# A change to a kernel

A Trainium2 kernel in Tile. Each change is traced through the code before it is run; then its result is given, and at the end why.

## The inputs

From the reference program:

~~~python
kernel_name = 'mk_gnn_preln_d4_gnn_r32_9e9c52'
~~~

The reference program's inputs, by name, type and shape:

~~~text
x: float32 [3125, 32]
src: int32 [103125]
dst: int32 [103125]
edge_attr_2: float32 [103125, 2]
edge_attr_3: float32 [103125, 3]
L0_gnn_w: float32 [4, 32, 32]
L0_gnn_fc_w: float32 [1, 64]
L0_gnn_fc_b: float32 [1]
L0_gnn_bias: float32 [32]
L1_gnn_W1_l: float32 [32, 64]
L1_gnn_b1: float32 [64]
L1_gnn_W1_r: float32 [32, 64]
L1_gnn_W2_l: float32 [64, 32]
L1_gnn_b2: float32 [32]
L1_gnn_W2_r: float32 [64, 32]
L2_gnn_g: float32 [32, 96]
L2_gnn_mu: float32 [3, 2]
L2_gnn_sigma: float32 [3, 2]
L2_gnn_root: float32 [32, 32]
L2_gnn_bias: float32 [32]
L3_gnn_stn1_w: float32 [125, 1, 64]
L3_gnn_stn1_b: float32 [64]
L3_gnn_stn2_w: float32 [125, 64, 64]
L3_gnn_stn2_b: float32 [64]
L3_gnn_stn3_w: float32 [64, 64]
L3_gnn_stn3_b: float32 [64]
L3_gnn_stn4_w: float32 [64, 3]
L3_gnn_stn4_b: float32 [3]
L3_gnn_conv_w: float32 [125, 32, 32]
L3_gnn_conv_b: float32 [32]
~~~

## The kernel

This version passes the check below. Parts that the changes do not touch are left out, as marked.

~~~python
from contextlib import ExitStack
import concourse.bass as bass
import concourse.tile as tile
from concourse import mybir
from concourse._compat import with_exitstack
from concourse.masks import make_identity
F32 = mybir.dt.float32
BF = mybir.dt.bfloat16
I32 = mybir.dt.int32
I16 = mybir.dt.int16
AF = mybir.ActivationFunctionType
OP = mybir.AluOpType
AX = mybir.AxisListType
PSUM = bass.MemoryType.PSUM
DRAM = bass.MemoryType.DRAM
P = 128
BIG = 1e30
BLK = 26
# ... lines 19 to 21 left out
KS = 5
K3 = KS**3
PAIRROWS = KS + 2
@with_exitstack
def kernel_body(ctx: ExitStack, tc: tile.TileContext, a: dict, out: bass.AP):
# ... lines 27 to 29 left out
    E = src.shape[0]
    NCH = -(-N // P)
    NPAD = NCH * P
    NCOL = (N // 64 + 1) * 64
# ... lines 34 to 38 left out
    const = ctx.enter_context(tc.tile_pool(name="const", bufs=1))
    dram = ctx.enter_context(tc.tile_pool(name="dram", bufs=1, space=DRAM))
# ... lines 41 to 78 left out
    def row_vector(name, width, start=0):
# ... lines 80 to 132 left out
        at = cf * P * P * k
# ... lines 134 to 138 left out
        rest = (E - nfull * P) * k
# ... lines 140 to 145 left out
    with tc.tile_pool(name="prep", bufs=2) as prep, tc.tile_pool(name="prep_ps", bufs=4, space=PSUM) as pps:
# ... lines 147 to 165 left out
                ps = pps.tile([P, P], F32, name="tps")
# ... lines 167 to 186 left out
                    ps = pps.tile([P, P], F32, name="tps")
# ... lines 188 to 216 left out
    def transposed(v, width, pool, ps_pool, name="vT"):
        vt = pool.tile([width, NPAD], F32, name=name)
        for c0 in range(0, NCH, 4):
# ... lines 220 to 227 left out
        for c0 in range(0, NCH, per):
# ... lines 229 to 235 left out
    def scatter(name, key, rows, per_tile, loads, dst_tile, width):
        with ExitStack() as st:
            work = st.enter_context(tc.tile_pool(name=f"{name}_w", bufs=3))
# ... lines 239 to 241 left out
            acc = psa.tile([P, banks * 512], F32, name="acc")
            for t0, n in blocks:
                ctx_b = loads(t0, n) if loads else None
                for t in range(t0, t0 + n):
                    lhs = per_tile(t, t - t0, ctx_b)
                    oh = work.tile([P, NCOL], BF, name="oh")
# ... lines 248 to 359 left out
    def spline_table(vt, w_ap, fin, fout, name):
        table = dram.tile([NPAD * K3, fout], F32, name=f"{name}_z")
        view = table.rearrange("(c p k) f -> c p (k f)", p=P, k=K3)
        width = K3 * fout
        with tc.tile_pool(name=f"{name}_zw", bufs=1) as wp, tc.tile_pool(name=f"{name}_zo", bufs=2) as zp, \
                tc.tile_pool(name=f"{name}_zps", bufs=6, space=PSUM) as zps:
# ... lines 366 to 407 left out
    with tc.tile_pool(name="l0", bufs=1) as l0:
        a_src = l0.tile([P, HEADS, NCH], F32, name="a_src")
        a_dst = l0.tile([P, HEADS, NCH], F32, name="a_dst")
        with tc.tile_pool(name="l0n", bufs=1) as pool, tc.tile_pool(name="l0n_ps", bufs=2, space=PSUM) as ps_pool:
# ... lines 412 to 427 left out
        with tc.tile_pool(name="mx", bufs=2) as pool, tc.tile_pool(name="mx_y", bufs=1, space=PSUM) as psy, \
                tc.tile_pool(name="mx_v", bufs=2, space=PSUM) as psv, \
                tc.tile_pool(name="mx_o", bufs=1, space=PSUM) as pso:
            for t0, n in blocks:
# ... lines 432 to 436 left out
                mx = pool.tile([P, BLK, HEADS], F32, name="mx")
# ... lines 438 to 457 left out
                first = pool.tile([P, BLK], F32, name="first")
# ... lines 459 to 467 left out
                for k0 in range(0, n, 2):
# ... lines 469 to 478 left out
                    for k in range(2):
                        new = pool.tile([P, HEADS, NCH], F32, name="new")
# ... lines 481 to 494 left out
        with tc.tile_pool(name="den_ps", bufs=1, space=PSUM) as psd:
# ... lines 496 to 527 left out
        with tc.tile_pool(name="l0m", bufs=3) as pool:
# ... lines 529 to 547 left out
        with tc.tile_pool(name=f"{name}_g", bufs=8) as pool:
# ... lines 549 to 561 left out
    with tc.tile_pool(name="l1", bufs=1) as l1:
        with tc.tile_pool(name="l1n", bufs=1) as pool:
# ... lines 564 to 572 left out
        with tc.tile_pool(name="l1m", bufs=1) as pool, tc.tile_pool(name="l1m_ps", bufs=2, space=PSUM) as ps_pool:
# ... lines 574 to 585 left out
    with tc.tile_pool(name="l2", bufs=1) as l2:
# ... lines 587 to 593 left out
        with tc.tile_pool(name="l2g", bufs=2) as pool:
# ... lines 595 to 603 left out
        with tc.tile_pool(name="l2n", bufs=1) as pool, tc.tile_pool(name="l2n_ps", bufs=2, space=PSUM) as ps_pool:
# ... lines 605 to 610 left out
        with tc.tile_pool(name="l2m", bufs=3) as pool:
# ... lines 612 to 633 left out
    w8 = spline.tile([P, T, 4, 2], F32, name="w8")
    base = spline.tile([P, 2, T], I32, name="base")
    hid3 = node.tile([P, NCH, HID], F32, name="hid3")
    with tc.tile_pool(name="s1", bufs=2) as pool, tc.tile_pool(name="s1_t", bufs=3, space=PSUM) as pst, \
# ... lines 638 to 689 left out
        with tc.tile_pool(name=f"s1l{i}", bufs=2) as pool:
            scatter(f"s1s{i}", "src", 3 * C, from_stage, staged_loader(pool, staged[i]),
                    hid3[:, :, i * C : (i + 1) * C], C)
    with tc.tile_pool(name="s1e", bufs=1) as pool, tc.tile_pool(name="s1e_ps", bufs=2, space=PSUM) as ps_pool:
# ... lines 694 to 696 left out
    with tc.tile_pool(name="s2", bufs=3) as pool:
# ... lines 698 to 711 left out
    with tc.tile_pool(name="s2l", bufs=2) as pool:
        scatter("s2s1", "src", 3 * C, from_stage, staged_loader(pool, staged2), hid3[:, :, C:], C)
    tabs = node.tile([P, 3, 3 * NCH], BF, name="tab_t")
    with tc.tile_pool(name="s3", bufs=1) as pool, tc.tile_pool(name="s3_ps", bufs=2, space=PSUM) as ps_pool:
# ... lines 716 to 721 left out
        tt = pool.tile([P, NCH, 3], F32, name="tt")
# ... lines 723 to 738 left out
    with tc.tile_pool(name="s4n", bufs=1) as pool, tc.tile_pool(name="s4n_ps", bufs=2, space=PSUM) as ps_pool:
# ... lines 740 to 742 left out
    with tc.tile_pool(name="s4", bufs=3) as pool:
        def conv(t, k, _):
# ... lines 745 to 756 left out
NAR = 17
ROW = NAR + K3 + 1
# ... lines 759 to 764 left out
class Places:
    def __init__(self, n_nodes, n_edges):
        self.n, self.nch = n_nodes, -(-n_nodes // P)
        self.regular = self.nch - 1
        rest = n_edges - n_nodes
        self.size = [min(P, n_nodes - s * P) for s in range(self.nch)]
        self.rate = [rest / n_nodes * z / n_nodes for z in self.size]
        self.per_edge = [rest / n_edges * z / n_nodes for z in self.size]
        self.tiles, self.full = [], []
        for s in range(self.nch):
            mean = self.rate[s] * n_nodes
            self.tiles.append(-(-round(mean + self.size[s] + 4 * mean**0.5) // P))
            self.full.append(int(mean + self.size[s] - SIGMAS * mean**0.5 - NEAR) // P)
        self.total = sum(self.tiles)
        self.tail = self.regular * self.tiles[0]
        self.chunks, self.needs = [], []
        for s in range(self.nch):
            off = []
            for n in range(n_nodes):
                even = self.rate[s] * (n + 0.5)
                at = even + min(max(n + 0.5 - s * P, 0.0), self.size[s])
                dev = (NEAR**2 + SIGMAS**2 * even) ** 0.5 + 2.0
                off.append((at - dev, at + dev))
            mine, need = [], []
            for k in range(self.tiles[s]):
                hit = [n for n in range(n_nodes) if off[n][0] <= k * P + P - 1 and off[n][1] >= k * P]
                mine.append((hit[0] // P, hit[-1] // P) if hit else mine[-1])
                e = ((k + 1) * P + 2) / self.per_edge[s]
                while e < n_edges and self.per_edge[s] * e - (NEAR**2 + SIGMAS**2 * self.per_edge[s] * e) ** 0.5 <= (k + 1) * P + 2:
                    e += P
                need.append(min(-(-n_edges // P), int(e) // P + 1))
            self.chunks.append(mine)
            self.needs.append(need)
        self.units = [Unit(self, [(s, k) for s in range(self.regular)]) for k in range(self.tiles[0])]
        step = 3
        for k in range(0, self.tiles[-1], step):
# ... lines 801 to 808 stand in the diff
        self.groups = self.regular_groups + [Group([u]) for u in self.units if u.t0 >= self.tail]
        self.groups.sort(key=lambda g: (g.need, g.hi, g.t0))
        for s in range(self.regular):
            spans = [(min(w[0] for w in g.windows_of(s)), max(w[1] for w in g.windows_of(s))) for g in self.regular_groups]
            for i, g in enumerate(self.regular_groups):
                had = max([h for _, h in spans[:i]], default=-1)
                later = min([l for l, _ in spans[i + 1 :]], default=self.nch)
                g.columns[s] = [(c, c <= had, c < later) for c in range(spans[i][0], spans[i][1] + 1)]
                assert max(had, spans[i][1]) - later < LIVE
    def tile(self, s, k):
        return k * self.regular + s if s < self.regular else self.tail + k
class Unit:
    def __init__(self, pl, tiles):
        self.tiles = tiles
        self.n = len(tiles)
        self.t0 = pl.tile(*tiles[0])
        self.need = max(pl.needs[s][k] for s, k in tiles)
        self.windows = [pl.chunks[s][k] for s, k in tiles]
        self.lo, self.hi = min(w[0] for w in self.windows), max(w[1] for w in self.windows)
class Group:
    def __init__(self, units):
# ... lines 830 to 832 left out
        self.need = max(u.need for u in units)
# ... lines 834 to 836 left out
        for u in units:
            for i, (s, k) in enumerate(u.tiles):
                self.sources.setdefault(s, []).append(u.t0 + i)
    def windows_of(self, s):
        return [u.windows[i] for u in self.units for i, (q, k) in enumerate(u.tiles) if q == s]
def places_of_edges(tc, a, pl, tr, fields_d, slot_d):
    nc = tc.nc
    E = a["src"].shape[0]
    N, nch, NT, S = pl.n, pl.nch, pl.total, pl.regular
    G = -(-tr // P)
    W = G * P
    H = tr // 2
    small = dict(allow_small_or_imprecise_dtypes=True)
    last = E - (tr - 1) * P
    assert 0 < last <= P and tr % 2 == 0 and H <= 512 < tr <= 1024
    with tc.tile_pool(name="bk", bufs=1) as pool:
        raw = {}
        for name, k, dt in (("src", 1, I32), ("dst", 1, I32), ("edge_attr_3", 3, F32), ("edge_attr_2", 2, F32)):
            t = raw[name] = pool.tile([P, G, P * k], dt, name=f"raw_{name}")
            nc.vector.memset(t[:, G - 1, :], 31 * P if dt is I32 else 0.0)
            off = a[name].offset
            def part(g, n, w):
                return bass.AP(tensor=a[name].tensor, offset=off + g * P * P * k, ap=[[P * k, n], [1, w]])
            q = nc.sync if k == 1 else nc.scalar
            q.dma_start(t[:, : G - 1, :], bass.AP(tensor=a[name].tensor, offset=off,
                                                  ap=[[P * k, P], [P * P * k, G - 1], [1, P * k]]))
            rest = tr - 1 - (G - 1) * P
            q.dma_start(t[:rest, G - 1, :], part(G - 1, rest, P * k))
# ... lines 865 to 888 left out
        ones = pool.tile([P, tr], F32, name="b_ones")
# ... lines 890 to 896 left out
        with tc.tile_pool(name="bk_r", bufs=1) as rp, tc.tile_pool(name="bk_tp", bufs=3, space=PSUM) as tps:
# ... lines 898 to 912 left out
            at = turned(lambda g: hi_r[:, g, :])
# ... lines 914 to 922 left out
            for d in range(2):
                at = turned(lambda g: raw["edge_attr_2"][:, g, :].rearrange("p (e d) -> p d e", d=2)[:, d, :])
# ... lines 925 to 930 left out
        before = [pool.tile([nch, tr], BF, name=f"b_before{i}") for i in range(2)]
        with tc.tile_pool(name="bk_ct", bufs=1, space=PSUM) as cps:
# ... lines 933 to 945 left out
        with tc.tile_pool(name="bk_rk", bufs=3, space=PSUM) as rps:
            for s in range(nch):
                rk = rps.tile([P, 2, 512], F32, name="b_rk")
                for i in range(2):
                    cols = slice(i * H, (i + 1) * H)
# ... lines 951 to 975 left out
        nc.vector.tensor_scalar(none, none, float(pl.tiles[0]), None, op0=OP.is_ge)
# ... lines 977 to 981 left out
        slot = pool.tile([P, tr], I32, name="b_slot")
# ... lines 983 to 1023 left out
        with tc.tile_pool(name="bk_fl", bufs=1, space=PSUM) as fps:
# ... lines 1025 to 1052 left out
def tile_gnn_places(ctx: ExitStack, tc: tile.TileContext, a: dict, out: bass.AP, pl, fields_d, slot_d):
# ... lines 1054 to 1056 left out
    NCH = pl.nch
    NPAD = NCH * P
    NT = pl.total
    KMAX = max(pl.tiles)
    S = pl.regular
    E = a["src"].shape[0]
# ... lines 1063 to 1065 left out
    F16 = mybir.dt.float16
    const = ctx.enter_context(tc.tile_pool(name="f_const", bufs=1))
    node = ctx.enter_context(tc.tile_pool(name="f_node", bufs=1))
    dram = ctx.enter_context(tc.tile_pool(name="f_dram", bufs=1, space=DRAM))
# ... lines 1070 to 1078 left out
    nc.gpsimd.iota(iota_n, pattern=[[1, NPAD]], base=0, channel_multiplier=0)
    node_of = const.tile([P, NCH], F32, name="node_of")
    nc.gpsimd.iota(node_of, pattern=[[P, NCH]], base=0, channel_multiplier=1, **small)
    big = const.tile([P, 1], F32, name="big")
    nc.vector.memset(big, BIG)
    ident_h = const.tile([P, P], F16, name="ident_h")
# ... lines 1085 to 1112 left out
    ws1 = const.tile([K3, HID], F32, name="ws1")
# ... lines 1114 to 1131 left out
    tab = dram.tile([P * NT, ROW], F32, name="tab")
    narrow_d = {g.t0: dram.tile([P, NAR * g.n], F32, name=f"narrow_d{g.t0}") for g in pl.groups}
    group_of = {u.t0: g for g in pl.groups for u in g.units}
# ... lines 1135 to 1140 stand in the diff
        nc.vector.tensor_sub(tmp, m, parts[0])
        nc.scalar.copy(parts[1], tmp)
        nc.vector.tensor_sub(parts[2], tmp, parts[1])
    def norm_relu(dst_tile, v, pool):
        mean = pool.tile([P, NCH], F32, name="ln_mean")
        nc.vector.tensor_reduce(mean, v, AX.X, OP.add)
# ... lines 1147 to 1152 left out
        nc.vector.tensor_reduce(var, sq, AX.X, OP.add)
# ... lines 1154 to 1164 left out
    def transposed(v, width, pool, ps_pool, name="vT"):
        vt = pool.tile([width, NPAD], F32, name=name)
        for c0 in range(0, NCH, 4):
# ... lines 1168 to 1171 left out
            nc.scalar.copy(vt[:, c0 * P : (c0 + n) * P], ps[:, : n * P])
# ... lines 1173 to 1175 left out
        for c0 in range(0, NCH, per):
# ... lines 1177 to 1188 left out
    def target_onehot(dst_tile, t, window):
        lo, hi = window
        w = (hi - lo + 1) * P
        nc.vector.tensor_scalar(dst_tile[:, :w], iota_n[:, lo * P : lo * P + w], ends[:, 1, t : t + 1], None, op0=OP.is_equal)
    def pieces(window, size):
        lo, hi = window
        at, end = lo * P, (hi + 1) * P
        while at < end:
            w = min(end, (at // size + 1) * size) - at
            yield at // size, at % size, w, at - lo * P
            at += w
    def bank_ends(windows, size):
        got = {}
        for t, w in enumerate(windows):
            for b, *_ in pieces(w, size):
                got.setdefault(b, [t, t])[1] = t
        return got
    def field(u, f, n):
        g = group_of[u.t0]
        return narrow_d[g.t0].rearrange("p (f t) -> p f t", f=NAR)[:, f : f + n, u.t0 - g.t0 : u.t0 - g.t0 + u.n]
# ... lines 1209 to 1219 left out
    def spline_weights(pool, name, ap, fin, fout):
        groups, rows = P // fin, 512 // fout
        banks = -(-K3 // rows)
        wk = pool.tile([P, -(-banks // groups), rows, fout], F32, name=name)
        for b in range(banks):
            g, n = b % groups, min(rows, K3 - b * rows)
# ... lines 1226 to 1228 left out
    def spline_rows(c, vt, wk, fin, fout, table, zp, zps, side, first_slot):
        view = table.rearrange("(c p i r) f -> c i p (r f)", p=P, i=KS - 1, r=KS * KS)
        groups, rows = P // fin, 512 // fout
        Q = KS * KS
        slabs = {}
        for k0 in range(0, K3, side * rows):
            ps = zps.tile([P, side * rows, fout], F32, name="z_ps")
            top = min(k0 + side * rows, K3)
            for k in range(k0, top, rows):
                b, n = k // rows, min(rows, K3 - k)
# ... lines 1239 to 1244 left out
            while k < top:
# ... lines 1246 to 1248 left out
                if i < KS - 1:
                    if i not in slabs:
                        slabs[i] = zp.tile([P, Q, 2, fout], F32, name="slab")
                    first_slot(slabs[i][:, r0 : r0 + n, 0, :], ps[:, k - k0 : end - k0, :])
# ... lines 1253 to 1259 stand in the diff
    s12 = ctx.enter_context(ExitStack())
    once12 = s12.enter_context(tc.tile_pool(name="s12", bufs=1))
    sums = once12.tile([P, NCH, K3 + 1], F32, name="sums")
    hsum = once12.tile([P, NCH, HID], F32, name="hsum")
    cst = ctx.enter_context(ExitStack())
    with tc.using_default_side("right"):
        carry = cst.enter_context(tc.tile_pool(name="cn_c", bufs=1)).tile([P, S, LIVE, P], F16, name="carry")
        cn_a = cst.enter_context(tc.tile_pool(name="cn", bufs=2))
    def pieces_from(window, lo, size):
        return pieces((window[0] - lo, window[1] - lo), size)
    BANK = 4 * P
    def count_edges(g, s, oh, cps, tps):
        cols = g.columns[s]
        lo, width = cols[0][0], len(cols)
        cn = cps.tile([P, 2, BANK], F32, name="cn0")
        tiles = [(u.t0 + i, u.windows[i]) for u in g.units for i, (q, k) in enumerate(u.tiles) if q == s]
        spans = {}
        for i, (t, w) in enumerate(tiles):
            for b, *_ in pieces_from(w, lo, BANK):
                spans.setdefault(b, [i, i])[1] = i
        for i, (t, w) in enumerate(tiles):
            od = cn_a.tile([P, 9 * P], BF, name="od3", bufs=4)
            target_onehot(od, t, w)
# ... lines 1283 to 1288 stand in the diff
        ended = 0
        k = 0
        while k < width:
            c, had, final = cols[k]
            m = k
            while m < width and cols[m][1:] == (had, final) and (m == k or not (had or not final) or cols[m][0] % LIVE):
                m += 1
            new = cf[:, k * P : m * P]
# ... lines 1297 to 1303 stand in the diff
                ended = m
# ... lines 1305 to 1313 stand in the diff
            nc.tensor.transpose(tp[:, i * P : (i + 1) * P], a_s[:, i * P : (i + 1) * P], ident_h)
        nc.scalar.copy(a_t[:, : n * P], tp[:, : n * P])
        nc.sync.dma_start(at_d[lo : lo + n, :, s * P : (s + 1) * P].rearrange("d p i -> p d i"),
                          a_t[:, : n * P].rearrange("p (d i) -> p d i", i=P))
    SB = 3
    assert S % SB == 0
    GK = max(len(g.units) for g in pl.groups)
    GT = max(g.n for g in pl.groups)
    with tc.tile_pool(name="ed", bufs=1) as once, tc.tile_pool(name="ed_pay", bufs=3) as pays, \
            tc.tile_pool(name="ed_s", bufs=2) as small_p, tc.tile_pool(name="s1", bufs=2) as pool, \
            tc.tile_pool(name="s1_acc", bufs=2, space=PSUM) as psa, tc.tile_pool(name="s1_ps", bufs=1, space=PSUM) as pst, \
# ... lines 1325 to 1333 stand in the diff
        for t0, t1 in ((pl.full[0] * S, pl.tail), (pl.tail + pl.full[-1], NT)):
            for t in range(t0, t1, EM):
                n = min(EM, t1 - t)
                nc.scalar.dma_start(tabv[:, t : t + n, :], empty[:, :n, :])
        def put_edges(t0):
            n = BLK
            at = small_p.tile([P, 8, BLK], F32, name="flds", bufs=3)
            nc.sync.dma_start(at, fields_d.rearrange("p (f t) -> p f t", f=8)[:, :, t0 : t0 + n])
            pay = pays.tile([P, BLK, ROW], F32, name="pay")
# ... lines 1343 to 1349 stand in the diff
            for k in range(KS):
                if k < KS - 1:
                    nc.vector.scalar_tensor_tensor(w15[:, :, k, :], cell, float(k), hat[:, :, 0, :],
# ... lines 1353 to 1360 left out
            nc.vector.tensor_mul(w25, w15[:, 0, :, None, :].to_broadcast([P, KS, KS, n]),
                                 w15[:, 1, None, :, :].to_broadcast([P, KS, KS, n]))
            nc.vector.tensor_mul(
# ... lines 1364 to 1370 stand in the diff
                    in_=pay[:, k, :], in_offset=None, bounds_check=P * NT - 1, oob_is_err=False)
                tc.declare_no_dep(put.ins, group="rows", reason="rows of different edges")
                tc.declare_no_dep(put.ins, group="units", reason="rows of tiles that are not complete yet")
                tc.add_to_no_dep_group("rows", put.ins)
# ... lines 1375 to 1380 stand in the diff
            if ns == SB:
                src = tabv[:, t0 : t0 + g.n, :].rearrange("e (k s) f -> e k (s f)", s=S)[:, :, s0 * ROW : (s0 + ns) * ROW]
                mine = tt[:, :m, :, :]
                into = mine.rearrange("p k s f -> p k (s f)")
                spread = lambda v: v.rearrange("p f (k s) -> p f k s", s=S)[:, :, :, s0 : s0 + ns]
            else:
                src = tabv[:, t0 : t0 + m, :].rearrange("e k f -> e (k f)")
                into = tt.rearrange("p k s f -> p (k s f)")[:, : m * ROW]
                mine = into.rearrange("p (k s f) -> p k s f", s=1, f=ROW)
# ... lines 1390 to 1392 left out
            for late in range(g.need, put, BLK):
                tc.declare_no_dep(got.ins, group=f"rows{late}", reason="rows of tiles that come later")
# ... lines 1395 to 1397 left out
            nv = spread(nar[:, :, : g.n])
            for k in range(m):
                nc.scalar.copy(nv[:, :, k, :].rearrange("p f s -> p s f"), mine[:, k, :, :NAR])
            for i in range(ns):
                s = g.units[0].tiles[s0 + i][0] if ns == SB else S
                oh = pool.tile([P, GK, P], F32, name="oh1")
                onehots(oh, iota_f, low[:, 0, :, i], m)
# ... lines 1405 to 1423 stand in the diff
            else:
                yield from add_tiles(g, nar, n, 0, 1)
            nc.sync.dma_start(narrow_d[g.t0].rearrange("p (f t) -> p f t", f=NAR), nar[:, :, :n])
            table_rows(pool, g.t0, n, nar[:, 8, :n], GT)
            for q0 in range(0, n, P):
                q = min(P, n - q0)
                lt = pst.tile([P, 2, P], F32, name="lt")
                for i, (row_d, dt) in enumerate(((lorow_d, BF), (dstrow_d, I16))):
                    nc.tensor.transpose(lt[:q, i, :], ends[:, i, g.t0 + q0 : g.t0 + q0 + q], ident)
                    lr = pool.tile([P, P], dt, name=f"lr{i}")
                    nc.scalar.copy(lr[:q], lt[:q, i, :])
                    nc.sync.dma_start(row_d[g.t0 + q0 : g.t0 + q0 + q], lr[:q])
            yield
        LAG = 2
        todo = [[g.need + LAG * BLK, (S if g.t0 < pl.tail else 1) + 1, group_steps(g)] for g in pl.groups]
        while put < tr:
            put_edges(put)
            put += BLK
            left = sum(n for at, n, _ in todo if at <= put)
            coming = min([at for at, *_ in todo if at > put], default=tr)
            quota = -(-left // max(1, (min(coming, tr) - put) // BLK))
            while quota and todo and todo[0][0] <= put:
                next(todo[0][2], None)
                todo[0][1] -= 1
                quota -= 1
# ... lines 1449 to 1460 stand in the diff
            step = tiles[1] - tiles[0]
            onehots(oh, iota_f, ends[:, 0, tiles[0] : tiles[-1] + 1 : step], n)
            acc = psa.tile([P, 8 * fout], F32, name="acc")
            for i, t in enumerate(tiles):
                g = gp.tile([P, RUN * 2 * fout], F32, name="g")
                nc.gpsimd.indirect_dma_start(
                    out=g, out_offset=None, in_=table[:rows], in_offset=bass.IndirectOffsetOnAxis(ap=base[:, t : t + 1], axis=0),
                    bounds_check=rows - RUN, oob_is_err=False)
# ... lines 1469 to 1484 stand in the diff
    def ready(groups, c):
        return [g for g in groups if g.hi == c]
    l0s = ctx.enter_context(ExitStack())
    l0s_right = {}
    def node_steps():
        with tc.tile_pool(name="cl", bufs=1, side="right") as pool, tc.tile_pool(name="cl_ps", bufs=1, space=PSUM, side="right") as cps, \
                tc.tile_pool(name="cl_t", bufs=1, space=PSUM, side="right") as tps:
            for g in pl.regular_groups:
                if not g.counted:
                    for s in range(S):
# ... lines 1495 to 1501 stand in the diff
            onehots(oh, iota_b, low_ends(0, s, 0, n), n)
            for c0 in range(0, NCH, 8):
                c1 = min(c0 + 7, NCH - 1)
                mine = [(t, (max(lo, c0), min(hi, c1))) for t, (lo, hi) in enumerate(pl.chunks[s]) if lo <= c1 and hi >= c0]
                spans = {}
                for t, w in mine:
                    for b, *_ in pieces_from(w, c0, BANK):
                        spans.setdefault(b, [t, t])[1] = t
                cn = cps.tile([P, 2, BANK], F32, name="cn0")
                for t, window in mine:
                    od = cn_a.tile([P, 9 * P], BF, name="od3", bufs=4)
                    target_onehot(od, pl.tile(s, t), window)
                    for b, at, w, f in pieces_from(window, c0, BANK):
                        nc.tensor.matmul(cn[:, b, at : at + w], oh[:, t, :], od[:, f : f + w],
                                         start=(t == spans[b][0]), stop=(t == spans[b][1]), skip_group_check=True)
# ... lines 1517 to 1524 stand in the diff
        hx = l0.tile([P, NCH, C + 1], F32, name="hx")
        nd8 = l0.tile([P, NCH, 2 * HEADS], F32, name="nd8")
        ht = l0.tile([C, NPAD], F32, name="ht0")
        vec = l0.tile([C, 2 * HEADS], F32, name="vec")
        wx = l0.tile([C + 1, HEADS, C + 1], F32, name="wx")
        with tc.tile_pool(name="l0n", bufs=1, side="right") as pool, tc.tile_pool(name="l0n_ps", bufs=1, space=PSUM, side="right") as ps_pool:
# ... lines 1531 to 1536 left out
            for o in range(2):
                nc.vector.tensor_mul(wv, w0, fc_w[:C, None, o * C : (o + 1) * C].to_broadcast([C, HEADS, C]))
                nc.vector.tensor_reduce(vec[:, o * HEADS : (o + 1) * HEADS], wv, AX.X, OP.add)
# ... lines 1540 to 1545 left out
        halves = [(0, 13), (13, NCH - 13)]
        thirds = [(0, 9), (9, 8), (17, NCH - 17)]
        top = l0.tile([P, 3, NCH, HEADS], F32, name="top")
# ... lines 1549 to 1555 stand in the diff
                nc.vector.tensor_copy(vrep, vec[:, HEADS:, None].to_broadcast([C, HEADS, P]))
                for hd in range(HEADS):
                    for i in range(4):
                        ps = ps_pool.tile([P, 512], F32, name="ad_ps")
                        nc.tensor.matmul(ps[:, :q], vrep[:, hd, :], ht[:, c0 * P + i * q : c0 * P + (i + 1) * q],
# ... lines 1561 to 1570 stand in the diff
                                                       top[:, j, s, hd : hd + 1])
                    yield 5.5
        l0s_right.update(l0=l0, hx=hx, nd8=nd8, wx=wx, top=top)
    steps = node_steps()
    owed = [0.0]
    def beside(us):
        owed[0] += us
        while owed[0] > 0.0:
# ... lines 1579 to 1588 stand in the diff
            nc.any.memset(g, 0.0)
        first = set()
        for c in range(NCH):
            rd = rdeg_src[:, c : c + 1]
            nc.vector.tensor_scalar(rd, sums[:, c, K3:], 1.0, None, op0=OP.max)
            nc.vector.reciprocal(rd, rd)
            ps = pst.tile([P, 512], F32, name="ps")
            nc.tensor.transpose(ps[:K3, :P], sums[:, c, :K3], ident)
            bts = pool.tile([K3, P], F32, name="bts")
            nc.scalar.copy(bts, ps[:K3, :P])
# ... lines 1599 to 1605 left out
            nc.scalar.copy(hts, ps[:, 256 : 256 + P])
            spline_rows(c, hts, wk, HID, HID, z2, zp, zps, 1, nc.scalar.copy)
            beside(4.0)
            for grp in ready(pl.groups, c):
                w8 = pool.tile([P, 8, GT], F32, name="w8")
                nc.sync.dma_start(w8[:, :, : grp.n], narrow_d[grp.t0].rearrange("p (f t) -> p f t", f=NAR)[:, 9:17, :])
                def w8_of(t):
                    return w8.rearrange("p (j c) t -> p j c t", c=4)[:, :, :, t - grp.t0, None]
                summed_rows(grp, HID, z2, w8_of, hsum, first, pool, gp, pp, psa, beside)
    with tc.tile_pool(name="s2t", bufs=1) as late, tc.tile_pool(name="s2u", bufs=2) as pool, \
            tc.tile_pool(name="s2t_ps", bufs=1, space=PSUM) as pst:
        nc.vector.tensor_mul(hsum, hsum, rdeg_src[:, :, None].to_broadcast([P, NCH, HID]))
        nc.vector.tensor_add(hsum, hsum, stn2_b[:, None, :].to_broadcast([P, NCH, HID]))
        elu(hsum, late, [P, NCH, HID])
        hid3 = late.tile([P, NCH, HID], F32, name="hid3")
        for c0 in range(0, NCH, 2):
            n = min(2, NCH - c0)
            ps = pst.tile([P, 512], F32, name="ps")
# ... lines 1624 to 1626 left out
            nc.scalar.copy(hts[:, : n * P], ps[:HID, : n * P])
# ... lines 1628 to 1631 left out
        elu(hid3, late, [P, NCH, HID])
        t3 = late.tile([P, NCH, 3], F32, name="t3")
        for c0 in range(0, NCH, 2):
            n = min(2, NCH - c0)
            ps = pst.tile([P, 512], F32, name="ps")
# ... lines 1637 to 1639 left out
            nc.scalar.copy(hts[:, : n * P], ps[:HID, : n * P])
# ... lines 1641 to 1652 left out
    for _ in steps:
        pass
    with tc.using_default_side("right"):
        if True:
# ... lines 1657 to 1684 left out
            for j, (c0, n) in enumerate(halves):
                w = n * P
                q = w // 4
                with tc.tile_pool(name=f"at{j}", bufs=2) as pool, tc.tile_pool(name=f"at{j}_ps", bufs=1, space=PSUM) as psa, \
                        tc.tile_pool(name=f"at{j}_o", bufs=1, space=PSUM) as pso:
                    for hd in range(HEADS):
# ... lines 1691 to 1696 left out
                        acc = psa.tile([C + 1, 4, 512], F32, name="acc0")
                        for d in range(NCH):
                            cnt = pool.tile([P, w], F16, name="cnt")
# ... lines 1700 to 1727 left out
        NB = NCH // PB
        WP = 3 * C + 1
        def mean_rows(name, v, counted):
            with tc.tile_pool(name=name, bufs=1) as once, tc.tile_pool(name=f"{name}_a", bufs=3) as pool, \
                    tc.tile_pool(name=f"{name}_ps", bufs=1, space=PSUM) as psa:
# ... lines 1733 to 1736 left out
                acc = psa.tile([P, NB, 512], F32, name="acc_m")
                for s in range(NCH):
                    cnt = pool.tile([P, NPAD], F16, name="cnt")
# ... lines 1740 to 1750 left out
        with tc.tile_pool(name="l1", bufs=1) as l1:
# ... lines 1752 to 1773 left out
        with tc.tile_pool(name="l2", bufs=1) as l2:
# ... lines 1775 to 1788 left out
            with tc.tile_pool(name="l2m", bufs=1) as pool, tc.tile_pool(name="l2w", bufs=2) as work, \
                    tc.tile_pool(name="l2_g", bufs=2, space=PSUM) as psg, tc.tile_pool(name="l2_acc", bufs=1, space=PSUM) as psa:
                spans = bank_ends([w for u in pl.units for w in u.windows], BANK)
                banks, at_tile = {}, 0
                for u in pl.units:
# ... lines 1794 to 1798 left out
                    for t0 in range(0, n, 5):
                        m = min(5, n - t0)
                        ps = psg.tile([P, 5, 3, C], F32, name="g_ps")
                        for t in range(m):
                            at = on[:, (t0 + t) * P : (t0 + t + 1) * P]
# ... lines 1804 to 1838 left out
    w8 = w8n.tile([P, 8, NT], F32, name="w8n")
    GN = max(g.n for g in pl.groups)
    with tc.tile_pool(name="np", bufs=1) as pool, tc.tile_pool(name="np2", bufs=2) as work, \
            tc.tile_pool(name="np_ps", bufs=1, space=PSUM) as ps_pool:
        for grp in pl.groups:
# ... lines 1844 to 1846 left out
            for u in grp.units:
                n, at = u.n, u.t0 - grp.t0
# ... lines 1849 to 1859 left out
                for i, (lo, hi) in enumerate(u.windows):
                    for d in range(lo, hi + 1):
                        nc.tensor.matmul(ps[1][:, i, :], ohd[d][:, i * P : (i + 1) * P], tparts[:, d, :],
                                         start=(d == lo), stop=(d == hi))
                for i in range(2):
                    nc.vector.tensor_reduce(te[i][:, :, at : at + n].rearrange("p d t -> p t d"),
                                            ps[i][:, :n, :].rearrange("p t (k d) -> p t d k", d=3), AX.X, OP.add)
# ... lines 1867 to 1875 left out
    z3 = dram.tile([NPAD * ZR, 2 * C], F32, name="z3")
    RG = P // C
    with tc.tile_pool(name="s4n", bufs=1) as once, tc.tile_pool(name="s4", bufs=2) as pool, tc.tile_pool(name="s4z", bufs=4) as zp, \
            tc.tile_pool(name="s4g", bufs=2 * GB) as gp, tc.tile_pool(name="s4p", bufs=3) as pp, \
            tc.tile_pool(name="s4n_ps", bufs=1, space=PSUM) as pst, tc.tile_pool(name="s4_z", bufs=2, space=PSUM) as zps, \
            tc.tile_pool(name="s4_acc", bufs=2, space=PSUM) as psa:
        wk = spline_weights(once, "wk3", a["L3_gnn_conv_w"], C, C)
        osum = once.tile([P, NCH, C], F32, name="osum")
        for i in range(2 * GB):
            g = gp.tile([P, RUN * 2 * C], F32, name="g")
            nc.any.memset(g, 0.0)
        norm_relu(h, xs, once)
        first = set()
        for c in range(NCH):
            h4 = pool.tile([P, RG, C], F32, name="h4")
            nc.vector.tensor_copy(h4, h[:, c, None, :].to_broadcast([P, RG, C]))
            ps = pst.tile([P, P], F32, name="tr3")
            nc.tensor.transpose(ps, h4.rearrange("p g f -> p (g f)"), ident)
            ht = pool.tile([P, P], F32, name="ht3")
            nc.scalar.copy(ht, ps)
            spline_rows(c, ht, wk, C, C, z3, zp, zps, 2, nc.vector.tensor_copy)
            for grp in ready(pl.groups, c):
                summed_rows(grp, C, z3, lambda t: w8.rearrange("p (j c) t -> p j c t", c=4)[:, :, :, t, None],
                            osum, first, pool, gp, pp, psa)
# ... lines 1900 to 1906 left out
def tile_gnn(ctx: ExitStack, tc: tile.TileContext, a: dict, out: bass.AP):
    N, E = a["x"].shape[0], a["src"].shape[0]
# ... lines 1909 to 1911 left out
    dram = ctx.enter_context(tc.tile_pool(name="g_dram", bufs=1, space=DRAM))
    fields_d = dram.tile([P, 8 * tr], F32, name="fields_d")
    slot_d = dram.tile([P, tr], I32, name="slot_d")
# ... lines 1915 to 1922 stand in the diff
    "L2_gnn_mu", "L2_gnn_sigma", "L2_gnn_root", "L2_gnn_bias", "L3_gnn_stn1_w", "L3_gnn_stn1_b",
    "L3_gnn_stn2_w", "L3_gnn_stn2_b", "L3_gnn_stn3_w", "L3_gnn_stn3_b", "L3_gnn_stn4_w", "L3_gnn_stn4_b",
    "L3_gnn_conv_w", "L3_gnn_conv_b",
# ... lines 1926 to 1943 left out
~~~

## The check

Each version is built for the chip and then run in the instruction-level simulator with its race detector on. The run must end, and the outputs must be finite and agree with the reference within bounds. A version can fail by a data race, a semaphore race, a deadlock, NaN or inf, wrong values, a read of memory that it has not written, or a refusal by the build. The simulator fills memory that was never written with NaN and refuses most reads of bytes that still belong to an earlier tile. Tile gives a tile its slot at its first write; tiles of one tag take their slots in the order in which the code first writes them, while other ready work may be reordered; a deadlock over slots is found when the kernel is built. The race detector takes semaphore waits and drains, with what follows from them, as order. Queue order serves between TensorE's matmuls and transposes, except in the row-tile case below; on another engine it does not order a compute instruction's write after an earlier compute instruction's read, whatever the distance. It also counts as data races, when nothing orders them, two engines on one PSUM bank and 32-partition quadrant, reads included; two matmuls from different row tiles of one tiling mode into one bank and quadrant; and two Pool instructions in which different Q7 cores both read or both write the same 16 partitions, the cores being counted from each operand's start partition. A wait on an engine's compute instruction covers its earlier compute instructions. Most reads of SBUF or PSUM bytes last written under another tensor's name are refused, padding included.

## Change 1, to the kernel above

~~~diff
--- before.py
+++ after.py
@@ -801,8 +801,7 @@
             self.units.append(Unit(self, [(self.regular, i) for i in range(k, min(k + step, self.tiles[-1]))]))
         self.units.sort(key=lambda u: (u.need, u.hi, u.t0))
         reg = [u for u in self.units if u.t0 < self.tail]
-        late = next(i for i, u in enumerate(reg) if u.need == reg[-1].need)
-        cuts = [0, 2] + list(range(5, late - 2, 5)) + [late, len(reg)]
+        cuts = [0, 2] + list(range(5, len(reg) - 9, 5)) + [len(reg) - 7, len(reg) - 3, len(reg)]
         self.regular_groups = [Group(reg[a:b]) for a, b in zip(cuts, cuts[1:])]
         for g in self.regular_groups:
             g.counted = g.need + 3 * BLK <= -(-n_edges // P)
@@ -1135,6 +1134,7 @@
     lorow_d = dram.tile([NT, P], BF, name="lorow_d")
     dstrow_d = dram.tile([NT, P], I16, name="dstrow_d")
     as_d = [dram.tile([P, NPAD], F16, name=f"as_d{s}") for s in range(NCH)]
+    off_d = [dram.tile([P, NPAD], BF, name=f"off_d{s}") for s in range(NCH)]
     at_d = dram.tile([NCH, P, NPAD], F16, name="at_d")
     def split(parts, m, tmp):
         nc.scalar.copy(parts[0], m)
@@ -1253,7 +1253,7 @@
                 if i:
                     nc.scalar.copy(slabs[i - 1][:, r0 : r0 + n, 1, :], ps[:, k - k0 : end - k0, :])
                     if r0 + n == Q:
-                        nc.sync.dma_start(view[c, i - 1], slabs.pop(i - 1).rearrange("p r i f -> p (r i f)"))
+                        nc.scalar.dma_start(view[c, i - 1], slabs.pop(i - 1).rearrange("p r i f -> p (r i f)"))
                 k = end
     z2 = dram.tile([NPAD * ZR, 2 * HID], F32, name="z2")
     tabv = tab.rearrange("(e t) f -> e t f", t=NT)
@@ -1283,6 +1283,11 @@
             for b, at, n, f in pieces_from(w, lo, BANK):
                 nc.tensor.matmul(cn[:, b, at : at + n], oh[:, i, :], od[:, f : f + n],
                                  start=(i == spans[b][0]), stop=(i == spans[b][1]), skip_group_check=True)
+        def finish():
+            add_counts(s, cols, cn, tps)
+        return finish
+    def add_counts(s, cols, cn, tps):
+        lo, width = cols[0][0], len(cols)
         a_s = cn_a.tile([P, 8 * P], F16, name="a_s")
         cf = cn.rearrange("p b c -> p (b c)")
         flat = carry[:, s].rearrange("p c i -> p (c i)")
@@ -1297,7 +1302,7 @@
             old = flat[:, c % LIVE * P : (c % LIVE + m - k) * P]
             to = a_s[:, k * P : m * P] if final else old
             if had:
-                nc.vector.tensor_add(to, new, old)
+                tc.keep_in_program_order(nc.vector.tensor_add(to, new, old))
             else:
                 nc.scalar.copy(to, new)
             if final:
@@ -1305,9 +1310,12 @@
             k = m
         if not ended:
             return
-        nc.sync.dma_start(as_d[s][:, lo * P : (lo + ended) * P], a_s[:, : ended * P])
-        turn_counts(s, lo, ended, a_s, tps)
-    def turn_counts(s, lo, n, a_s, tps):
+        counts_out(s, lo, ended, a_s, tps)
+    def counts_out(s, lo, n, a_s, tps):
+        nc.sync.dma_start(as_d[s][:, lo * P : (lo + n) * P], a_s[:, : n * P])
+        off = cn_a.tile([P, 8 * P], BF, name="a_off", bufs=1)
+        nc.scalar.activation(off[:, : n * P], a_s[:, : n * P], AF.Relu, bias=big, scale=-BIG)
+        nc.sync.dma_start(off_d[s][:, lo * P : (lo + n) * P], off[:, : n * P])
         a_t = cn_a.tile([P, 8 * P], F16, name="a_t")
         tp = tps.tile([P, 8 * P], F16, name="cn1")
         for i in range(n):
@@ -1325,9 +1333,7 @@
             tc.tile_pool(name="s1_cn", bufs=2, space=PSUM) as cps, tc.tile_pool(name="s1_ct", bufs=1, space=PSUM) as tps:
         slot = once.tile([P, tr], I32, name="slot")
         nc.sync.dma_start(slot, slot_d)
-        ones = once.tile([P, BLK], F32, name="ones")
-        nc.vector.memset(ones, 1.0)
-        EM = 6
+        EM = 5
         empty = once.tile([P, EM, ROW], F32, name="empty")
         nc.gpsimd.memset(empty, 0.0)
         nc.gpsimd.memset(empty[:, :, :2], -1.0)
@@ -1343,7 +1349,7 @@
             pos = small_p.tile([P, 3, BLK], F32, name="pos")
             nc.vector.tensor_scalar(pos, at[:, 5:8], float(KS - 1), None, op0=OP.mult)
             cell, hat = cells(nc, small_p, pos, n)
-            nc.scalar.copy(pay[:, :, 0:8].rearrange("p t f -> p f t"), at)
+            nc.vector.tensor_copy(pay[:, :, 0:8].rearrange("p t f -> p f t"), at)
             corner_weights(nc, small_p, cell, hat, n, pay[:, :, 9:17].rearrange("p t (c i) -> p c i t", i=2), pay[:, :, 8])
             w15 = small_p.tile([P, 3, KS, BLK], F32, name="w15")
             tmp = small_p.tile([P, 3, BLK], F32, name="w15_t")
@@ -1364,7 +1370,7 @@
                 pay[:, :, NAR : NAR + K3].rearrange("p t (i k) -> p i k t", k=KS),
                 w25.rearrange("p i j t -> p (i j) t")[:, :, None, :].to_broadcast([P, KS * KS, KS, n]),
                 w15[:, 2, None, :, :].to_broadcast([P, KS * KS, KS, n]))
-            nc.scalar.copy(pay[:, :, ROW - 1 :], ones[:, :n, None])
+            nc.vector.memset(pay[:, :, ROW - 1 :], 1.0)
             for k in range(n):
                 put = nc.gpsimd.indirect_dma_start(
                     out=tab, out_offset=bass.IndirectOffsetOnAxis(ap=slot[:, t0 + k : t0 + k + 1], axis=0),
@@ -1375,6 +1381,19 @@
                 tc.add_to_no_dep_group(f"rows{t0}", put.ins)
         summed = set()
         put = 0
+        def finish_sums(s, acc, counts):
+            if s in summed:
+                tc.keep_in_program_order(nc.vector.tensor_add(sums[:, s, :], sums[:, s, :], acc[:, : K3 + 1]))
+            else:
+                summed.add(s)
+                nc.scalar.copy(sums[:, s, :], acc[:, : K3 + 1])
+            if counts:
+                counts()
+        open_steps = []
+        def behind(finish):
+            open_steps.append(finish)
+            if len(open_steps) > 1:
+                open_steps.pop(0)()
         def add_tiles(g, nar, m, s0, ns):
             t0, off = g.t0, s0 if ns == SB else 0
             tt = pool.tile([P, GK, SB, ROW], F32, name="tt")
@@ -1405,19 +1424,16 @@
                 acc = psa.tile([P, 512], F32, name="acc1")
                 for k in range(m):
                     nc.tensor.matmul(acc[:, : K3 + 1], oh[:, k, :], mine[:, k, i, NAR:], start=(k == 0), stop=(k == m - 1))
-                if s in summed:
-                    nc.vector.tensor_add(sums[:, s, :], sums[:, s, :], acc[:, : K3 + 1])
-                else:
-                    summed.add(s)
-                    nc.scalar.copy(sums[:, s, :], acc[:, : K3 + 1])
+                counts = None
                 if g.counted:
                     ohb = cn_a.tile([P, GK, P], BF, name="oh3")
                     nc.scalar.copy(ohb[:, :m], oh[:, :m])
-                    count_edges(g, s, ohb, cps, tps)
+                    counts = count_edges(g, s, ohb, cps, tps)
+                behind(lambda s=s, acc=acc, counts=counts: finish_sums(s, acc, counts))
                 yield
         def group_steps(g):
             n = g.n
-            nar = pool.tile([P, NAR, GT], F32, name="nar", bufs=1)
+            nar = pool.tile([P, NAR, GT], F32, name="nar", bufs=2)
             if g.t0 < pl.tail:
                 for s0 in range(0, S, SB):
                     yield from add_tiles(g, nar, len(g.units), s0, SB)
@@ -1449,12 +1465,25 @@
                 if not todo[0][1]:
                     for _ in todo.pop(0)[2]:
                         pass
-        for *_, steps in todo:
-            for _ in steps:
-                pass
+        while todo:
+            for item in list(todo):
+                if next(item[2], todo) is todo:
+                    todo.remove(item)
+        for finish in open_steps:
+            finish()
         assert put == tr
     def summed_rows(grp, fout, table, w8_of, total, first, pool, gp, pp, psa, beside=None):
         rows = (grp.hi + 1) * P * ZR
+        last = []
+        def add_up(s, acc):
+            v = acc.rearrange("p (c f) -> p f c", c=8)
+            if s not in first:
+                first.add(s)
+                tc.keep_in_program_order(nc.vector.tensor_reduce(total[:, s, :], v, AX.X, OP.add))
+            else:
+                part_sum = pool.tile([P, fout], F32, name="part_sum")
+                tc.keep_in_program_order(nc.vector.tensor_reduce(part_sum, v, AX.X, OP.add))
+                nc.vector.tensor_add(total[:, s, :], total[:, s, :], part_sum)
         for s, tiles in grp.sources.items():
             n = len(tiles)
             oh = pool.tile([P, GK, P], F32, name="oh2")
@@ -1469,16 +1498,13 @@
                 prod = pp.tile([P, 2, 4, fout], F32, name="prod")
                 nc.vector.tensor_mul(prod, corners(g, fout), w8_of(t).to_broadcast([P, 2, 4, fout]))
                 nc.tensor.matmul(acc, oh[:, i, :], prod.rearrange("p j c f -> p (j c f)"), start=(i == 0), stop=(i == n - 1))
-            v = acc.rearrange("p (c f) -> p f c", c=8)
-            if s not in first:
-                first.add(s)
-                nc.vector.tensor_reduce(total[:, s, :], v, AX.X, OP.add)
-            else:
-                part_sum = pool.tile([P, fout], F32, name="part_sum")
-                nc.vector.tensor_reduce(part_sum, v, AX.X, OP.add)
-                nc.vector.tensor_add(total[:, s, :], total[:, s, :], part_sum)
+                if last and i == min(2, n - 1):
+                    add_up(*last.pop())
+            last.append((s, acc))
             if beside:
                 beside(0.8 * n)
+        for q, t in last:
+            add_up(q, t)
     def corners(g, fout):
         ap = [list(d) for d in g.ap]
         return bass.AP(tensor=g.tensor, offset=g.offset, ap=[ap[0], [KS * 2 * fout, 2], [fout, 4], [1, fout]])
@@ -1495,7 +1521,7 @@
                         m = len(g.units)
                         oh = pool.tile([P, GK, P], BF, name="oh4", bufs=2)
                         onehots(oh, iota_b, low_ends(0, s, g.units[0].tiles[s][1], m), m)
-                        count_edges(g, s, oh, cps, tps)
+                        count_edges(g, s, oh, cps, tps)()
                         yield 3.5
             s, n = S, pl.tiles[-1]
             oh = pool.tile([P, n, P], BF, name="oh5", bufs=1)
@@ -1517,8 +1543,7 @@
                 w = (c1 + 1 - c0) * P
                 a_s = cn_a.tile([P, 8 * P], F16, name="a_s")
                 nc.scalar.copy(a_s[:, :w], cn.rearrange("p b c -> p (b c)")[:, :w])
-                nc.sync.dma_start(as_d[s][:, c0 * P : c0 * P + w], a_s[:, :w])
-                turn_counts(s, c0, c1 + 1 - c0, a_s, tps)
+                counts_out(s, c0, c1 + 1 - c0, a_s, tps)
                 yield 4.0
         cst.close()
         l0 = l0s.enter_context(tc.tile_pool(name="l0", bufs=1, side="right"))
@@ -1549,7 +1574,7 @@
         for j, (c0, n) in enumerate(thirds):
             w = n * P
             q = w // 4
-            with tc.tile_pool(name=f"mx{j}", bufs=2, side="right") as pool, tc.tile_pool(name=f"mx{j}c", bufs=1, side="right") as once, \
+            with tc.tile_pool(name=f"mx{j}", bufs=4, side="right") as pool, tc.tile_pool(name=f"mx{j}c", bufs=1, side="right") as once, \
                     tc.tile_pool(name=f"mx{j}_ps", bufs=2, space=PSUM, side="right") as ps_pool:
                 adr = once.tile([P, HEADS, w], F32, name="adr")
                 vrep = once.tile([C, HEADS, P], F32, name="vrep")
@@ -1561,10 +1586,8 @@
                                          start=True, stop=True)
                         nc.scalar.copy(adr[:, hd, i * q : (i + 1) * q], ps[:, :q])
                 for s in range(NCH):
-                    cnt = pool.tile([P, w], F16, name="cnt")
-                    nc.sync.dma_start(cnt, as_d[s][:, c0 * P : c0 * P + w])
-                    off = pool.tile([P, w], F32, name="off")
-                    nc.scalar.activation(off, cnt, AF.Relu, bias=big, scale=-BIG)
+                    off = pool.tile([P, w], BF, name="off")
+                    nc.sync.dma_start(off, off_d[s][:, c0 * P : c0 * P + w])
                     junk = pool.tile([P, w], F32, name="junk", bufs=1)
                     for hd in range(HEADS):
                         nc.vector.tensor_tensor_reduce(junk, adr[:, hd, :], off, 1.0, -BIG, OP.subtract, OP.max,
@@ -1579,10 +1602,12 @@
             took = next(steps, None)
             owed[0] -= 1e9 if took is None else took
     GB = 6
-    with tc.tile_pool(name="s2c", bufs=1) as once, tc.tile_pool(name="s2", bufs=2) as pool, \
-            tc.tile_pool(name="s2z", bufs=3) as zp, tc.tile_pool(name="s2g", bufs=GB) as gp, \
-            tc.tile_pool(name="s2p", bufs=3) as pp, tc.tile_pool(name="s2_acc", bufs=1, space=PSUM) as psa, \
-            tc.tile_pool(name="s2_ps", bufs=1, space=PSUM) as pst, tc.tile_pool(name="s2_z", bufs=3, space=PSUM) as zps:
+    early = dict(reuse_waits="tile")
+    with tc.tile_pool(name="s2c", bufs=1, **early) as once, tc.tile_pool(name="s2g", bufs=GB, **early) as gp, \
+            tc.tile_pool(name="s2p", bufs=3, **early) as pp, tc.tile_pool(name="s2", bufs=2, **early) as pool, \
+            tc.tile_pool(name="s2z", bufs=3, **early) as zp, tc.tile_pool(name="s2_acc", bufs=2, space=PSUM, **early) as psa, \
+            tc.tile_pool(name="s2_ps", bufs=1, space=PSUM, **early) as pst, \
+            tc.tile_pool(name="s2_z", bufs=2, space=PSUM, **early) as zps:
         wk = spline_weights(once, "wk", a["L3_gnn_stn2_w"], HID, HID)
         for i in range(GB):
             g = gp.tile([P, RUN * 2 * HID], F32, name="g")
@@ -1915,8 +1940,6 @@
     cond = places_of_edges(tc, a, pl, tr, fields_d, slot_d)
     with tc.If(cond == 1) as cmp:
         tile_gnn_places(tc, a, out, pl, fields_d, slot_d)
-    with cmp.Else():
-        kernel_body(tc, a, out)
 _INS = [
     "x", "src", "dst", "edge_attr_2", "edge_attr_3", "L0_gnn_w", "L0_gnn_fc_w", "L0_gnn_fc_b", "L0_gnn_bias",
     "L1_gnn_W1_l", "L1_gnn_b1", "L1_gnn_W1_r", "L1_gnn_W2_l", "L1_gnn_b2", "L1_gnn_W2_r", "L2_gnn_g",
~~~

### Trace

1. Hunks in order.
 - `cuts`: regular units are regrouped; the last two groups are always `reg[len-7:len-3]` and `reg[len-3:]`. This touches `GK`, `GT` and `columns`.
 - `off_d`: new DRAM tiles, BF, one per chunk.
 - `spline_rows`: the slab store moves from the sync queue to the scalar queue.
 - `count_edges` is split; it returns `finish`, which calls `add_counts`. Tag `cn0` is held longer.
 - One `tensor_add` is kept in program order.
 - `turn_counts` becomes `counts_out`, with a new tag `a_off` (bufs=1) and a store to `off_d`.
 - `ones` is dropped and `EM` goes from 6 to 5.
 - The two `pay` copies move from ScalarE to VectorE.
 - `finish_sums`, `open_steps` and `behind` are new; `acc1` is held one step longer.
 - `nar` goes from bufs=1 to 2.
 - The tail loop over `todo` changes from group after group to round robin.
 - `summed_rows`: the reduce is deferred into `add_up`.
 - `node_steps`: `count_edges(...)()` and `counts_out`.
 - `mx` pools: bufs=4, and `off` is loaded from `off_d` as BF.
 - `s2` pools are reordered, with `reuse_waits="tile"`, `s2_acc` 2 and `s2_z` 2.
 - The `Else` branch with `kernel_body` is removed.

2. `off_d`: who writes it before the read? `counts_out` writes `off_d[s][:, lo*P : (lo+n)*P]` next to the same columns of `as_d`, from all three callers that formerly wrote `as_d`. The reader `nc.sync.dma_start(off, off_d[s][:, c0 * P : c0 * P + w])` therefore has the coverage that `as_d` has. The values are Relu(BIG - BIG*count): 1e30 at count 0 and 0 at count 1 or more. BF holds 1e30 up to rounding, and the BF value stays finite. This closes on the range of BF.

3. The deferred step in steady state: `behind` keeps one entry. At step i+1, `acc1` and `cn0` of i+1 are first written, then `finish` of i runs. Two `acc1` slots and two `cn0` slots (2 banks each) are live at once. `s1_acc` bufs=2 and `s1_cn` bufs=2 cover exactly that. Step i+2 needs the slot of i, whose reader is already earlier in the code. The lambda binds `s=s, acc=acc, counts=counts`, and `add_counts` takes `cols` and `cn` from one `count_edges` call, so no late binding occurs.

4. PSUM in the `s1` phase: `acc1` 2 banks, `lt` 1, `cn0` 4, `cn1` (8*128*2 = 2048 B) 1, making 8 of 8 and unchanged. In `s2`, `acc` goes 1 to 2 and `z_ps` 3 to 2, so the sum there is unchanged.

5. The `pay` writes: `tensor_copy` and `memset` on VectorE in SBUF are legal, with fp32 in and out. The dropped `ones` has no other printed reader.

6. The round-robin tail. Question: which groups are still in `todo` when `put == tr`? An entry's start is `g.need + LAG * BLK`, that is need + 52. It is advanced in the main loop only if that is at most `put`, whose largest value is `tr`. Every group with need above tr - 52 is thus untouched when the tail begins.

7. Needs of the last groups. `need` is capped at `-(-n_edges // P)` = tr. For chunk s, `tiles[s]` is the ceiling of (mean + size + 4*sqrt(mean)) / 128, where the expected total is mean + size. The unit `len-4` ends at tile count len-3, which is at most about total + 4 sigma - 256. The `while` in `needs` runs until the mean less `SIGMAS` deviations passes that count. `SIGMAS` stands in unseen lines; with 32 edges per node besides the self loops (mean 4096, sigma about 64) len is 35, and unit `len-4` ends at 32*128 = 4096. That is already the mean, so e starts past `n_edges` and need is capped at tr. Both last regular groups, R1 and R2, then have need = tr. For R2 this is certain, since its last tile lies beyond the expected total and e starts past `n_edges`.

8. The last chunk: its tiles form units of up to 3, and each is its own group (`[Group([u]) for u in self.units if u.t0 >= self.tail]`). Its last unit T also ends past the expected total, so need = tr. Sorting is by `(need, hi, t0)`. The late windows reach chunk `nch-1`, so `hi` ties, and t0 puts R1, R2, then T. The remaining list holds at least R1, R2, T, and probably another tail group.

9. First round of the new loop. `next` on R1 enters `add_tiles(g, nar, m, 0, 3)`. It allocates `tt = pool.tile([P, GK, SB, ROW], F32, name="tt")` from `s1`, bufs=2, fills it, copies into `nar`, runs i=0 (`oh1`, `acc1`) and yields. The `yield` stands inside `for i in range(ns)`, so `tt` is still needed for i=1 and i=2: `mine[:, k, i, NAR:]`. R2 does the same. Both `tt` slots and both `nar` slots are now held. T then allocates a third `tt`, a third `nar`, a third `oh1` and a third `acc1`.

10. Can T's `tt` get a slot? It needs R1's or R2's `tt` released, which requires their matmuls for i=1 and i=2. Those write R1's next `acc1`, which the code first writes in round 2, after T's `acc1` in round 1. Tiles of one tag are first written in code order, so R1's round-2 `acc1` waits for T's `acc1`. T's `acc1` is written by a matmul that reads T's `tt` (`mine`). The cycle is T's `tt` → R1's i=1, 2 matmuls → R1's next `acc1` → T's `acc1` → T's `tt`. R2 closes the same cycle.

11. Does reordering escape it? Reordering of other ready work does not change the first-write order of `acc1`. `nar` shows a second cycle: T's `nar` needs R1's, which lives until the `narrow_d` store after 24 steps, while `tt` and `acc1` of those steps queue behind T. In the old tail each generator was exhausted before the next one began, so `tt` was always released. Two slots serve two interleaved groups but not three.

12. Could there be only two groups, or T first? T first would release its `tt` in one step. The sort key puts T after the regular groups at equal need and `hi`, and R1, R2 and T all carry tr at the end. The only leeway is unseen constants shifting R1, and an earlier regular group or tail group would then still be present.

13. Remaining places. `summed_rows` defers one `acc`, with `s2_acc` bufs=2, and `add_up` comes after at most 3 matmuls of the next source, so it closes. The `g` prefill with `nc.any.memset` over `GB` slots is kept. The SBUF sum cannot be formed from the printed lines; `nar` now takes two slots of 17*120*4 = 8,160 bytes. What `reuse_waits` does is not printed.

14. Weighing: the slot cycle in the tail loop is structural and met while the kernel is built, before any value or race matters. Space and the new pool option are unproven. The forecast is a deadlock over the `tt`, `acc1` and `nar` slots.

Verdict before the run: it deadlocks (chance of passing: 10 in 100).

### Result

The version deadlocked.

~~~text
DeadlockException: Deadlock detected!
Tile w8_14765 (needed by I-14766, InstDMACopy from kernel.py::1636) is waiting for a slot of tag 'w8' (without tag= or offset=, a tile's tag is its name) of pool 's2' (bufs=2); all of that tag's slots are held by w8_12182, w8_13186.
Tile oh2_12249 (needed by I-12250, InstTensorTensor from kernel.py::1187) is waiting for a slot of tag 'oh2' (without tag= or offset=, a tile's tag is its name) of pool 's2' (bufs=2); all of that tag's slots are held by oh2_12184, oh2_12201.
Tile od3_11919 (needed by I-11920, InstTensorScalarPtr from kernel.py::1192) is waiting for a slot of tag 'od3' (without tag= or offset=, a tile's tag is its name) of pool 'cn' (bufs=4); all of that tag's slots are held by od3_11885, od3_11889, od3_11893, od3_11915.
Tile tt_10937 (needed by I-10938, InstDMACopy from kernel.py::1410) is waiting for a slot of tag 'tt' (without tag= or offset=, a tile's tag is its name) of pool 's1' (bufs=2); all of that tag's slots are held by tt_10888, tt_10920.
If the tiles on a line above must be live at the same time, raise bufs= for their tag or give some of them another tag.
  line 1963, in kernel: with _tile.TileContext(nc) as tc:
~~~

## Why change 1 failed

Another version passed the same check. Against the failing version:

~~~diff
--- before.py
+++ after.py
@@ -1465,10 +1465,11 @@
                 if not todo[0][1]:
                     for _ in todo.pop(0)[2]:
                         pass
-        while todo:
-            for item in list(todo):
-                if next(item[2], todo) is todo:
-                    todo.remove(item)
+        rest = [steps for *_, steps in todo]
+        while rest:
+            for steps in rest[:2]:
+                if next(steps, rest) is rest:
+                    rest.remove(steps)
         for finish in open_steps:
             finish()
         assert put == tr
~~~

The tail loop `for item in list(todo)` advances every remaining group by one step per round. `add_tiles` yields inside `for i in range(ns)`, so a regular group keeps its `tt` over two yields: later steps still read `mine[:, k, i, NAR:]`. Pool `s1` gives `tt` two slots.

With three or more groups in the round, two regular ones can hold both slots while a third group asks for another. To free a slot, an earlier group must run its next steps. Their `acc1` tiles are first written after the third group's `acc1` in code order, and that one's matmul reads the `tt` that has no slot. The message shows the wait: `tt_10937` waits while `tt_10888` and `tt_10920` hold both slots. Its waits for `od3`, `oh2` and `w8` carry higher instruction numbers and are likely consequences; the message does not link them.

The repair's `for steps in rest[:2]` lets at most two generators be open, matching two slots each of `tt` and `nar`. That removes the cycle and is a cure. The rule is that tiles of one tag are first written in code order; it comes from the stated check, and the slot count from the code and the message.

On a chip. The build stops while the instructions are being ordered, so no program exists and nothing reaches a chip.

The trace in hindsight. The forecast was right, and by the true cause. Steps 9 and 10 decided it: `tt` lives across yields, has two slots, and a third interleaved group closes the cycle through `acc1`. Step 2 counts loosely: its three callers are two printed calls of `counts_out`, one of them reached on two paths. Steps 7, 8 and 12 worked without the left-out `SIGMAS`, so which groups remained was partly a guess; the message confirms only that a third `tt` was wanted, and does not name its groups. The second cycle, over `nar` in step 11, is not in the message; the passing version keeps bufs=2 there and opens two groups at most, so it lacks that fault. The passing run settles the doubts on space and `reuse_waits` in the build and simulator.

To carry over. When generators that yield while holding pool tiles are interleaved, count how many can be open at once and compare that with `bufs` of each tag held across a yield.
